# The ScalarEngine's order of work in the phase 1 loop body: attention transposes, payload fills and layernorm scaling

A Trainium2 kernel in raw Bass, reviewed for correctness before it was run.

## The reference

~~~python
import numpy as np
import jax
import jax.numpy as jnp
def _softmax(x, axis=-1):
    return jax.nn.softmax(x, axis=axis)
def _gelu(x):
    return jax.nn.gelu(x, approximate=True)
def _silu(x):
    return jax.nn.silu(x)
def _sigmoid(x):
    return jax.nn.sigmoid(x)
def _layernorm(x, axis=-1, eps=1e-05):
    m = jnp.mean(x, axis=axis, keepdims=True)
    v = jnp.var(x, axis=axis, keepdims=True)
    return (x - m) / jnp.sqrt(v + eps)
def _scatter_add(tgt, idx, src, axis=0):
    return tgt.at[idx].add(src)
def _segment_sum(src, seg, n):
    return jax.ops.segment_sum(src, seg, n)
kernel_name = 'mk_xattn_ffn_d1_seqx_r8_1ece05'
def setup_inputs(seed: int=0):
    np.random.seed(seed)
    _w = jnp.asarray
    def _rec_inputs():
        import jax
        import jax.numpy as jnp
        _rk = jax.random.key(seed)
        x = 7.22e-05 + 1 * jax.random.normal(jax.random.fold_in(_rk, 1), (16, 256, 128), jnp.float32)
        _lenS = 256 - jax.random.randint(jax.random.fold_in(_rk, 7), (16,), 0, max(1, 256 // 4) + 1, jnp.int32)
        _lenS2 = 64 - jax.random.randint(jax.random.fold_in(_rk, 8), (16,), 0, max(1, 64 // 4) + 1, jnp.int32)
        _ctx_768P = jax.random.normal(jax.random.fold_in(_rk, 11), (16, 16, 96), jnp.float32)
        _ctx_768c = jax.random.dirichlet(jax.random.fold_in(_rk, 511), 0.3 * jnp.ones((16,), jnp.float32), (16, 64))
        _ctx_768t = jnp.einsum('bsk,bkd->bsd', _ctx_768c, _ctx_768P)
        _ctx_768t = _ctx_768t * jax.lax.rsqrt(jnp.mean(jnp.square(_ctx_768t)) + 1e-12) * 0.953939
        ctx_768 = -0.000191848 + 0.999787 * (_ctx_768t + 0.3 * jax.random.normal(jax.random.fold_in(_rk, 611), (16, 64, 96), jnp.float32))
        return (x, ctx_768)
    x, ctx_768 = _rec_inputs()
    def _L0_xattn_setup():
        import math
        import jax, jax.numpy as jnp
        import numpy as np
        B, SQ, SKV = (4, 256, 256)
        D_EMBED, D_CROSS, D_ATT, N_HEADS = (128, 96, 128, 16)
        D_HEAD = D_ATT // N_HEADS
        def _split_heads(t):
            b, s, _ = t.shape
            return t.reshape(b, s, N_HEADS, D_HEAD).transpose(0, 2, 1, 3)
        key = jax.random.key(seed)
        ks = jax.random.split(key, 10)
        s_e = 1.0 / math.sqrt(D_EMBED)
        s_c = 1.0 / math.sqrt(D_CROSS)
        s_a = 1.0 / math.sqrt(D_ATT)
        return {'x': jax.random.normal(ks[0], (B, SQ, D_EMBED), jnp.float32), 'y': jax.random.normal(ks[1], (B, SKV, D_CROSS), jnp.float32), 'Wq': jax.random.normal(ks[2], (D_EMBED, D_ATT), jnp.float32) * s_e, 'bq': jax.random.normal(ks[3], (D_ATT,), jnp.float32) * 0.01, 'Wk': jax.random.normal(ks[4], (D_CROSS, D_ATT), jnp.float32) * s_c, 'bk': jax.random.normal(ks[5], (D_ATT,), jnp.float32) * 0.01, 'Wv': jax.random.normal(ks[6], (D_CROSS, D_ATT), jnp.float32) * s_c, 'bv': jax.random.normal(ks[7], (D_ATT,), jnp.float32) * 0.01, 'Wo': jax.random.normal(ks[8], (D_ATT, D_EMBED), jnp.float32) * s_a, 'bo': jax.random.normal(ks[9], (D_EMBED,), jnp.float32) * 0.01}
    _L0_xattn_all = _L0_xattn_setup()
    _L0_xattn_in = {k: v for k, v in _L0_xattn_all.items() if k in ('Wq', 'bq', 'Wk', 'bk', 'Wv', 'bv', 'Wo', 'bo')}
    del _L0_xattn_all
    def _L0_ffn_setup():
        import jax, jax.numpy as jnp
        import numpy as np
        from jax import lax
        HIDDEN = 128
        INTER = 64
        E = 64
        K = 6
        G = 8
        TG = 4
        NSH = 2
        ISH = INTER * NSH
        def _moe_forward(hidden_states, gate_w, gate_bias, eg_w, eu_w, ed_w, sg_w, su_w, sd_w):
            B, S, H = hidden_states.shape
            x = hidden_states.reshape(-1, H)
            T = x.shape[0]
            shared = jax.nn.silu(x @ sg_w.T) * (x @ su_w.T) @ sd_w.T
            logits = x @ gate_w.T
            scores = jax.nn.sigmoid(logits) + gate_bias
            group_scores = scores.reshape(T, G, E // G).max(axis=-1)
            _, sel_groups = lax.top_k(group_scores, TG)
            group_mask = jnp.zeros((T, G), scores.dtype).at[jnp.arange(T)[:, None], sel_groups].set(1.0)
            mask = jnp.repeat(group_mask, E // G, axis=1)
            masked_scores = scores * mask
            topk_w, topk_i = lax.top_k(masked_scores, K)
            topk_w = topk_w / (topk_w.sum(axis=-1, keepdims=True) + 1e-08)
            comb = jnp.zeros((T, E), x.dtype).at[jnp.arange(T)[:, None], topk_i].add(topk_w)
            h = jax.nn.silu(jnp.einsum('th,eih->eti', x, eg_w)) * jnp.einsum('th,eih->eti', x, eu_w)
            routed = jnp.einsum('eti,ehi,te->th', h, ed_w, comb)
            return (shared + routed).reshape(B, S, H)
        key = jax.random.key(seed)
        ks = jax.random.split(key, 9)
        s = 0.02
        return {'hidden_states': jax.random.normal(ks[0], (1, 128, HIDDEN), jnp.float32), 'gate_w': jax.random.normal(ks[1], (E, HIDDEN), jnp.float32) * s, 'gate_bias': jnp.zeros((E,), jnp.float32), 'eg_w': jax.random.normal(ks[2], (E, INTER, HIDDEN), jnp.float32) * s, 'eu_w': jax.random.normal(ks[3], (E, INTER, HIDDEN), jnp.float32) * s, 'ed_w': jax.random.normal(ks[4], (E, HIDDEN, INTER), jnp.float32) * s, 'sg_w': jax.random.normal(ks[5], (ISH, HIDDEN), jnp.float32) * s, 'su_w': jax.random.normal(ks[6], (ISH, HIDDEN), jnp.float32) * s, 'sd_w': jax.random.normal(ks[7], (HIDDEN, ISH), jnp.float32) * s}
    _L0_ffn_all = _L0_ffn_setup()
    _L0_ffn_in = {k: v for k, v in _L0_ffn_all.items() if k in ('gate_w', 'gate_bias', 'eg_w', 'eu_w', 'ed_w', 'sg_w', 'su_w', 'sd_w')}
    del _L0_ffn_all
    return {'x': x, 'ctx_768': ctx_768, 'L0_xattn_Wq': _L0_xattn_in['Wq'], 'L0_xattn_bq': _L0_xattn_in['bq'], 'L0_xattn_Wk': _L0_xattn_in['Wk'], 'L0_xattn_bk': _L0_xattn_in['bk'], 'L0_xattn_Wv': _L0_xattn_in['Wv'], 'L0_xattn_bv': _L0_xattn_in['bv'], 'L0_xattn_Wo': _L0_xattn_in['Wo'], 'L0_xattn_bo': _L0_xattn_in['bo'], 'L0_ffn_gate_w': _L0_ffn_in['gate_w'], 'L0_ffn_gate_bias': _L0_ffn_in['gate_bias'], 'L0_ffn_eg_w': _L0_ffn_in['eg_w'], 'L0_ffn_eu_w': _L0_ffn_in['eu_w'], 'L0_ffn_ed_w': _L0_ffn_in['ed_w'], 'L0_ffn_sg_w': _L0_ffn_in['sg_w'], 'L0_ffn_su_w': _L0_ffn_in['su_w'], 'L0_ffn_sd_w': _L0_ffn_in['sd_w']}
def reference(x, ctx_768, L0_xattn_Wq, L0_xattn_bq, L0_xattn_Wk, L0_xattn_bk, L0_xattn_Wv, L0_xattn_bv, L0_xattn_Wo, L0_xattn_bo, L0_ffn_gate_w, L0_ffn_gate_bias, L0_ffn_eg_w, L0_ffn_eu_w, L0_ffn_ed_w, L0_ffn_sg_w, L0_ffn_su_w, L0_ffn_sd_w):
    import jax
    import jax.numpy as jnp
    def _L0_xattn_ref(x, y, Wq, bq, Wk, bk, Wv, bv, Wo, bo):
        import math
        import jax, jax.numpy as jnp
        import numpy as np
        B, SQ, SKV = (4, 256, 256)
        D_EMBED, D_CROSS, D_ATT, N_HEADS = (128, 96, 128, 16)
        D_HEAD = D_ATT // N_HEADS
        def _split_heads(t):
            b, s, _ = t.shape
            return t.reshape(b, s, N_HEADS, D_HEAD).transpose(0, 2, 1, 3)
        q = _split_heads(x @ Wq + bq)
        k = _split_heads(y @ Wk + bk)
        v = _split_heads(y @ Wv + bv)
        scale = 1.0 / math.sqrt(D_HEAD)
        scores = jnp.einsum('bhqd,bhkd->bhqk', q, k) * scale
        weights = jax.nn.softmax(scores, axis=-1)
        out = jnp.einsum('bhqk,bhkd->bhqd', weights, v)
        out = out.transpose(0, 2, 1, 3).reshape(x.shape[0], x.shape[1], D_ATT)
        return out @ Wo + bo
    def _L0_ffn_ref(hidden_states, gate_w, gate_bias, eg_w, eu_w, ed_w, sg_w, su_w, sd_w):
        import jax, jax.numpy as jnp
        import numpy as np
        from jax import lax
        HIDDEN = 128
        INTER = 64
        E = 64
        K = 6
        G = 8
        TG = 4
        NSH = 2
        ISH = INTER * NSH
        def _moe_forward(hidden_states, gate_w, gate_bias, eg_w, eu_w, ed_w, sg_w, su_w, sd_w):
            B, S, H = hidden_states.shape
            x = hidden_states.reshape(-1, H)
            T = x.shape[0]
            shared = jax.nn.silu(x @ sg_w.T) * (x @ su_w.T) @ sd_w.T
            logits = x @ gate_w.T
            scores = jax.nn.sigmoid(logits) + gate_bias
            group_scores = scores.reshape(T, G, E // G).max(axis=-1)
            _, sel_groups = lax.top_k(group_scores, TG)
            group_mask = jnp.zeros((T, G), scores.dtype).at[jnp.arange(T)[:, None], sel_groups].set(1.0)
            mask = jnp.repeat(group_mask, E // G, axis=1)
            masked_scores = scores * mask
            topk_w, topk_i = lax.top_k(masked_scores, K)
            topk_w = topk_w / (topk_w.sum(axis=-1, keepdims=True) + 1e-08)
            comb = jnp.zeros((T, E), x.dtype).at[jnp.arange(T)[:, None], topk_i].add(topk_w)
            h = jax.nn.silu(jnp.einsum('th,eih->eti', x, eg_w)) * jnp.einsum('th,eih->eti', x, eu_w)
            routed = jnp.einsum('eti,ehi,te->th', h, ed_w, comb)
            return (shared + routed).reshape(B, S, H)
        return _moe_forward(hidden_states, gate_w, gate_bias, eg_w, eu_w, ed_w, sg_w, su_w, sd_w)
    x = x + _L0_xattn_ref(_layernorm(x, axis=-1), ctx_768, L0_xattn_Wq, L0_xattn_bq, L0_xattn_Wk, L0_xattn_bk, L0_xattn_Wv, L0_xattn_bv, L0_xattn_Wo, L0_xattn_bo)
    x = x + _L0_ffn_ref(_layernorm(x, axis=-1), L0_ffn_gate_w, L0_ffn_gate_bias, L0_ffn_eg_w, L0_ffn_eu_w, L0_ffn_ed_w, L0_ffn_sg_w, L0_ffn_su_w, L0_ffn_sd_w)
    return x
_drawn_inputs = setup_inputs
def setup_inputs(seed=0):
    import zlib
    import numpy as np
    out = dict(_drawn_inputs(seed))
    spreads = {'L0_ffn_gate_bias': (0.0, 0.8)}
    factors = {'L0_xattn_bq': 8.0,
     'L0_xattn_bk': 8.0,
     'L0_xattn_bv': 6.351,
     'L0_xattn_bo': 5.77,
     'L0_ffn_gate_w': 8.0,
     'L0_ffn_eg_w': 8.0,
     'L0_ffn_eu_w': 8.0,
     'L0_ffn_ed_w': 8.0,
     'L0_ffn_sg_w': 8.0,
     'L0_ffn_su_w': 8.0,
     'L0_ffn_sd_w': 8.0}
    for name, (base, spread) in spreads.items():
        noise = np.random.default_rng([zlib.crc32(name.encode()), seed]).standard_normal(out[name].shape)
        drawn = base * np.exp(spread * noise) if base else spread * noise
        out[name] = jnp.asarray(drawn.astype(out[name].dtype))
    for name, factor in factors.items():
        out[name] = (out[name] * factor).astype(out[name].dtype)
    return out
~~~

## The kernel before

This version passed the check below.

Parts that the change does not touch are left out, as marked.

~~~python
from contextlib import ExitStack
import numpy as np
import concourse.bass as bass
from concourse import mybir
F32 = mybir.dt.float32
BF16 = mybir.dt.bfloat16
I32 = mybir.dt.int32
U32 = mybir.dt.uint32
ALU = mybir.AluOpType
ACT = mybir.ActivationFunctionType
AX = mybir.AxisListType
P = 128
B = 16
TPB = 2
TOK = TPB * P
KV = 64
D = 128
DC = 96
NH = 16
DH = D // NH
HP = NH // 2
VW = 2 * (DH + 1)
E = 64
INTER = 64
G = 8
TG = 4
TOPK = 6
QUAD = 4
SLOTS = 4
PAGES = E + B * TOK * TOPK // P
NQ = PAGES // QUAD
CODE, EXPERT, WEIGHT = D, D + 1, D + 2
PC = D + 3
FILL = B * TOK * TOPK // P // B
FIRST_FILL = PAGES % FILL
FILLS = PAGES // FILL
FILLS_AHEAD = 1 + (E - FIRST_FILL) // FILL + 1
NO_CODE = 1000000
SCALE = 1.0 / float(np.sqrt(DH))
EPS = 1e-5
BIG = 3.0e38
TAKEN = -1.0e38
ROUTE_STEPS = 20
PLACE_STEPS = 21
NCONST = 9
MADE = 12
def build(nc, x, ctx_rows, wq, bq, wk, bk, wv, bv, wo, bo, gate_w, gate_bias, eg, eu, ed, sg, su, sd, out, pages, results):
    with ExitStack() as ctx:
        def sb(name, shape, dt=F32):
            return ctx.enter_context(nc.sbuf_tensor(name, shape, dt))
        def ps(name, cols):
            return ctx.enter_context(nc.psum_tensor(name, [P, cols], F32))
        def sem(name):
            return ctx.enter_context(nc.semaphore(name))
# ... lines 55 to 263 left out
            def load_quads(i, first):
                for j in range(SLOTS):
                    q = i * SLOTS + j
                    if not first:
                        sp.wait_ge(code_ready, q - SLOTS + 1)
                    sp.dma_start(pg[j][:, :, :], quad_v[bass.ds(q, 1), :, :, :].rearrange(
                        "a p g c -> (a p) g c")).then_inc(page_in[j], 16)
            load_quads(0, True)
            with sp.Fori(1, NQ // SLOTS) as i:
                load_quads(i, False)
            for j in range(SLOTS):
                sp.wait_ge(y_out[j], 16 * QUAD * NQ // SLOTS)
            sp.wait_ge(gu_done, NQ)
            def load_results(i, first):
                for j in range(SLOTS):
                    n = i * SLOTS + j
                    if not first:
                        sp.wait_ge(summed, n - SLOTS + 1)
                    sp.dma_start(ys[j], ys_v[:, bass.ds(n * 2, 2), :, :]).then_inc(ys_in[j], 16)
            load_results(0, True)
            with sp.Fori(1, B // SLOTS) as i:
                load_results(i, False)
            sp.wait_ge(out_done, 16 * B)
        @block.gpsimd
        def _(pool):
            pool.memset(ident[:, :], 0.0).then_inc(zeroed, 1)
            pool.memset(before[:, :], 1.0).then_inc(zeroed, 1)
            pool.memset(head_mask[:, :], 1.0).then_inc(zeroed, 1)
            pool.memset(zeros[:, :], 0.0).then_inc(made, 1)
            pool.memset(eps_s[:, :], EPS).then_inc(made, 1)
            pool.memset(minus_half[:, :], -0.5).then_inc(made, 1)
            pool.memset(grp[:, :, G:], BIG).then_inc(made, 1)
            pool.memset(msk[:, :, E:], BIG).then_inc(made, 1)
            pool.wait_ge(zeroed, 3)
            pool.affine_select(out=ident[:, :], in_=ident[:, :], compare_op=ALU.not_equal, fill=1.0, base=0,
                               pattern=[[-1, P]], channel_multiplier=1).then_inc(made, 1)
            pool.affine_select(out=before[:, :], in_=before[:, :], compare_op=ALU.is_ge, fill=0.0, base=-1,
                               pattern=[[1, P]], channel_multiplier=-1).then_inc(made, 1)
            pool.affine_select(out=head_mask[:, :], in_=head_mask[:, :], compare_op=ALU.is_ge, fill=0.0, base=0,
                               pattern=[[-DH, NH]], channel_multiplier=1).then_inc(halved, 1)
            pool.wait_ge(halved, 1)
            pool.affine_select(out=head_mask[:, :], in_=head_mask[:, :], compare_op=ALU.is_ge, fill=0.0, base=DH - 1,
                               pattern=[[DH, NH]], channel_multiplier=-1).then_inc(made, 1)
            pool.iota(iota_e[:, :], [[1, E]], base=0, channel_multiplier=0,
                      allow_small_or_imprecise_dtypes=True).then_inc(made, 1)
            pool.iota(base2[:, :], [[P, E]], base=2 * P, channel_multiplier=0,
                      allow_small_or_imprecise_dtypes=True).then_inc(made, 1)
            for t in range(TPB):
                pool.iota(payload[t][:, :, CODE].bitcast(I32), [[1, TOPK]], base=t * P * TOPK - TOK * TOPK,
                          channel_multiplier=TOPK).then_inc(made, 1)
            pool.memset(v_all[:, :, :, :], 0.0).then_inc(values_zeroed, 1)
            def inverse_deviations(b, side, first, after):
                part = slice(first, after)
                pool.tensor_tensor(ve[:, part], mv[:, part, 1], eps_s[:, part], ALU.add).then_inc(ve_done, 1)
                pool.wait_ge(ve_done, b + 3)
                pool.tensor_tensor(rstd[side][:, part], ve[:, part], minus_half[:, part], ALU.pow).then_inc(rstd_done, 1)
            def centre(n, dst, part, centred):
                pool.tensor_tensor(dst[:, :, :], xb[:, bass.ds(TPB * n, TPB), :], mv[:, part, 0:1].to_broadcast([P, TPB, D]),
                                   ALU.subtract).then_inc(centred, 1)
            of_x, of_x2 = slice(0, TPB), slice(TPB, 2 * TPB)
            def expand_k(n):
                pool.wait_ge(k_ready, n + 1)
                pool.tensor_tensor(k_exp[:, :, :], k_t[:, :].unsqueeze(1).to_broadcast([P, NH, KV]),
                                   head_mask[:, :].unsqueeze(2).to_broadcast([P, NH, KV]),
                                   ALU.mult).then_inc(kexp_ready, 1)
            def wait_payload(n, t):
                pool.wait_ge(place_ready, TPB * n + t + 1)
                pool.wait_ge(payload_x, TPB * n + t + 1)
                pool.wait_ge(prefilled, 16 * (n + FILLS_AHEAD))
                pool.wait_ge(spared, TPB * n + t)
                pool.tensor_tensor(spare[:, :], zeros[:, 0:1], zeros[:, 0:1], ALU.add).then_inc(spared, 1)
            def scatter(t, ks=range(TOPK)):
                for k in ks:
                    pool.indirect_dma_start(out=pages[:, :], out_offset=bass.IndirectOffsetOnAxis(
                        ap=place_i[t][:, k:k + 1], axis=0), in_=payload[t][:, k, :], in_offset=None,
                        bounds_check=PAGES * P - 1, oob_is_err=False).then_inc(scattered[t], 16)
            def body(b, side):
                s0, s1, s2, so, s3, s4 = stages(b)
                if s3:
                    pool.wait_ge(mv2_done, TPB * (b - 1))
                    if not isinstance(b, int) or b >= 4:
                        pool.wait_ge(payload_x, TPB * (b - 3))
                    centre(b - 2, xn2[side], of_x2, x2c_ready)
                if s0:
                    pool.wait_ge(mv1_done, TPB * (b + 3))
                    pool.wait_ge(xt_done, b + 2)
                if s0 or s3:
                    inverse_deviations(b, side, 0 if s0 else TPB, 2 * TPB if s3 else TPB)
                if s3:
                    pool.wait_ge(rstd_done, b + 3)
                    pool.wait_ge(x2c_ready, b - 1)
                    pool.tensor_tensor(xn2[side][:, :, :], xn2[side][:, :, :],
                                       rstd[side][:, of_x2].unsqueeze(2).to_broadcast([P, TPB, D]), ALU.mult).then_inc(xn2_ready, TPB)
                if s0:
                    centre(b + 2, xn, of_x, xc_ready)
                if s1:
                    expand_k(b + 1)
                if s4:
                    wait_payload(b - 3, 0)
                    scatter(0)
                    wait_payload(b - 3, 1)
                    scatter(1)
            pool.wait_ge(mv1_done, TPB)
            inverse_deviations(-2, 0, 0, TPB)
            centre(0, xn, of_x, xc_ready)
            loop, last = phase1(body)
            with pool.Fori(loop.start, loop.stop, loop.step) as b:
                body(b, 0)
                body(b + 1, 1)
            for b in last:
                body(b, b % 2)
            def quads(i):
                for j in range(SLOTS):
                    q = i * SLOTS + j
                    pool.wait_ge(code_ready, q + 1)
                    pool.wait_ge(y_ready, q + 1)
                    pool.wait_ge(spared, q + TPB * B)
                    pool.tensor_tensor(spare[:, :], zeros[:, 0:1], zeros[:, 0:1], ALU.add).then_inc(spared, 1)
                    for g in range(QUAD):
                        pool.indirect_dma_start(out=results[:, :], out_offset=bass.IndirectOffsetOnAxis(
                            ap=codes[j][:, g:g + 1], axis=0), in_=y_s[j][:, g, :], in_offset=None,
                            bounds_check=B * TOK * TOPK - 1, oob_is_err=False).then_inc(y_out[j], 16)
            with pool.Fori(0, NQ // SLOTS) as i:
                quads(i)
        @block.scalar
        def _(act):
            def copy(dst, src):
                return act.activation(dst, src, ACT.Copy)
            def transposed_x(n):
                act.wait_ge(xt_done, n + 1)
                copy(xn_t[:, :], bank_q[:, 0:TOK]).then_inc(xts_ready, 1)
                copy(ctx_t[:, :], bank_q[0:DC, TOK:TOK + P]).then_inc(xts_ready, 1)
            def evacuate_qk(n):
                act.wait_ge(qkv_done, n + 1)
                act.activation(k_t[:, :], bank_q[:, TOK:TOK + KV], ACT.Identity, bias=bk_s[:, 0:1]).then_inc(k_ready, 1)
                act.activation(q_t[:, :], bank_q[:, 0:TOK], ACT.Identity, bias=bqs_s[:, 0:1], scale=SCALE).then_inc(q_ready, 1)
            def transposed_x2(n):
                act.wait_ge(x2t_done, n + 1)
                copy(x2_t[:, :], bank_r[:, 0:TOK]).then_inc(x2t_ready, 1)
                copy(x_all[:, bass.ds(n * TOK, TOK)], bank_r[:, 0:TOK]).then_inc(x2t_ready, 1)
            def exps(b, j):
                if j == 0:
                    act.wait_ge(shifted, b + 1)
                    act.activation(p_s[:, j, :], p_s[:, j, :], ACT.Exp).then_inc(p_ready, 1)
                else:
                    act.wait_ge(negated, b + 1)
                    for h in range(NH):
                        part = slice(h * KV, (h + 1) * KV)
                        last = act.activation(p_s[:, j, part], bank_s[j][:, part], ACT.Exp, bias=minus_max[:, h:h + 1])
                    last.then_inc(p_ready, 1)
            def copy_pt(b, j):
                act.wait_ge(pt_done, TPB * b + j + 1)
                copy(p_t[:, j, :], bank_s[j][:, :]).then_inc(pt_ready, 1)
            def sigmoid_exp(n):
                act.wait_ge(logit_done, n + 1)
                act.activation(sig[:, :, :].rearrange("p t e -> p (t e)"), bank_r[:, TOK:TOK + TPB * E], ACT.Exp,
                               scale=-1.0).then_inc(sig_ready, 1)
            def scale_x(n, side):
                act.wait_ge(xc_ready, n + 1)
                for t in range(TPB):
                    act.activation(xn[:, t, :], xn[:, t, :], ACT.Identity, scale=rstd[side][:, t:t + 1]).then_inc(xn_ready, 1)
            def copy_ranks(n):
                act.wait_ge(ranks_done, n + 1)
                act.wait_ge(placed, PLACE_STEPS * TPB * n)
                copy(ranks[:, :, :, :].rearrange("p a t e -> p (a t e)"), bank_r[:, 0:TOK]).then_inc(ranks_ready, 1)
            def fill_payload(n, side, t):
                act.wait_ge(xn2_ready, TPB * n + t + 1)
                act.wait_ge(scattered[t], 16 * TOPK * n)
                copy(payload[t][:, :, 0:D], xn2[side][:, t, :].unsqueeze(1).to_broadcast([P, TOPK, D])).then_inc(payload_x, 1)
            def gate_up_weights(w):
                act.wait_ge(wgu_done, w + 2)
                copy(w_gu[:, bass.ds(4 * w, 4), :].rearrange("p e (u i) -> p u e i", u=2),
                     bank_w[:, :].rearrange("p (u e i) -> p u e i", u=2, e=4)).then_inc(wgu_ready, 1)
            def down_weights(w):
                act.wait_ge(wd_done, w + 2)
                for a in range(2):
                    copy(w_d[:, bass.ds(4 * w, 4), :].rearrange("p (j a) h -> p j a h", a=2)[:, :, a, :],
                         bank_w[a * INTER:(a + 1) * INTER, 0:2 * P].rearrange("p (j h) -> p j h", j=2)).then_inc(wd_ready, 1)
            def body(b, side):
                s0, s1, s2, so, s3, s4 = stages(b)
                if s1:
                    transposed_x(b + 1)
                if s4:
                    copy_ranks(b - 3)
                    fill_payload(b - 3, 1 - side, 0)
                if s2:
                    exps(b, 0)
                if s1:
                    evacuate_qk(b + 1)
                if s2:
                    exps(b, 1)
                if s3:
                    transposed_x2(b - 2)
                if so:
                    act.wait_ge(ot_done, b)
                    copy(o_t[:, :], bank_o[:, 0:TOK]).then_inc(ot_ready, 1)
                if s2:
                    copy_pt(b, 0)
                if s3:
                    sigmoid_exp(b - 2)
                if s4:
                    fill_payload(b - 3, 1 - side, 1)
                if s2:
                    copy_pt(b, 1)
                if s0:
                    scale_x(b + 2, side)
                if s2:
                    gate_up_weights(b)
                    down_weights(b)
            act.wait_ge(gwt_done, 1)
            copy(gw_t[:, :], bank_r[:, 0:E]).then_inc(gwt_ready, 1)
            scale_x(0, 0)
            act.wait_ge(dve_made, 2)
            act.wait_ge(const_in, 16 * NCONST)
            act.wait_ge(wgu_done, 1)
            copy(sg_t[:, :], bank_w[:, 0:P]).then_inc(wgu_ready, 1)
            copy(su_t[:, :], bank_w[:, P:2 * P]).then_inc(wgu_ready, 1)
            act.wait_ge(wd_done, 1)
            copy(sd_t[:, :], bank_w[:, 0:P]).then_inc(wd_ready, 2)
            loop, last = phase1(body)
            with act.Fori(loop.start, loop.stop, loop.step) as b:
                body(b, 0)
                body(b + 1, 1)
            for b in last:
                body(b, b % 2)
            def page_x(q, j):
                act.wait_ge(pxt_done, q + 1)
                copy(pxt[j % 2][:, :], xt_ps[j % 2]).then_inc(pxt_ready, 1)
            def page_result(i, j, first):
                act.wait_ge(y_done, i * SLOTS + j + 1)
                if not first:
                    act.wait_ge(y_out[j], 16 * QUAD * i)
                act.wait_ge(code_ready, i * SLOTS + j + 1)
                for g in range(QUAD):
                    scaled = act.activation(y_s[j][:, g, :], bank_o[:, g * D:(g + 1) * D], ACT.Identity,
                                            scale=scales[j][:, g:g + 1])
                scaled.then_inc(y_ready, 1)
            def quads(i, first, last):
                for j in range(SLOTS):
                    q = i * SLOTS + j
                    act.wait_ge(gu_done, q + 1)
                    if not (first and j == 0):
                        act.wait_ge(h_ready, q)
                    act.activation(s_act[:, :, :], gu_ps[j % 2].rearrange("p (g u i) -> p g u i", g=QUAD, u=2)[:, :, 0, :],
                                   ACT.Silu).then_inc(act_ready, 1)
                    if j == 0:
                        act.wait_ge(sh_gate, i + 1)
                        act.activation(sh_act[:, :], bank_r[:, 0:TOK], ACT.Silu).then_inc(sh_silu, 1)
                    if j + 1 < SLOTS:
                        page_x(q + 1, j + 1)
                    elif not last:
                        page_x(q + 1, 0)
                    if j > 0:
                        page_result(i, j - 1, first)
                page_result(i, SLOTS - 1, first)
            act.activation(sh_act[:, 0:1], zeros[:, 0:1], ACT.Silu).then_inc(silu_loaded, 1)
            act.wait_ge(silu_loaded, 1)
            page_x(0, 0)
            quads(0, True, False)
            with act.Fori(1, NQ // SLOTS - 1) as i:
                quads(i, False, False)
            quads(NQ // SLOTS - 1, False, True)
            def store(n):
                act.wait_ge(summed, n + 1)
                act.dma_start(out_v[:, bass.ds(n * TPB, TPB), :], xb[:, bass.ds(n * TPB, TPB), :]).then_inc(out_done, 16)
            with act.Fori(0, B) as n:
                store(n)
        @block.vector
        def _(dve):
            dve.memset(empty[:, :, :], 0.0).then_inc(empty_zeroed, 1)
            dve.wait_ge(empty_zeroed, 1)
            dve.memset(empty[:, :, CODE:CODE + 1].bitcast(I32), NO_CODE).then_inc(empty_ready, 1)
            dve.wait_ge(made, MADE)
            dve.memset(fill[:, :], 0.0)
            dve.memset(ones_h[:, :], 1.0)
            for g in range(QUAD):
                dve.memset(digit[:, g:g + 1], float(E ** g))
            dve.memset(next_page[1][:, :], float(E)).then_inc(dve_made, 1)
            def x_tile(i):
                return xb[:, bass.ds(i, 1), :].rearrange("p t h -> p (t h)")
            def stats(n, t, st, st_done):
                dve.bn_stats(st[:, t, :], x_tile(TPB * n + t)).then_inc(st_done, 1)
            def aggregate(st, mv, mv_done):
                for t in range(TPB):
                    dve.bn_aggr(mv[:, t, :], st[:, t, :]).then_inc(mv_done, 1)
            def maxima(b, j):
                dve.wait_ge(scores_done, TPB * b + j + 1)
                dve.tensor_reduce(mx[:, j, :], bank_s[j][:, :].rearrange("p (h k) -> p h k", k=KV), AX.X,
                                  ALU.max).then_inc(mx_done, 1)
            def shift(b):
                dve.wait_ge(mx_done, TPB * b + 1)
                dve.tensor_tensor(p_s[:, 0, :].rearrange("p (h k) -> p h k", k=KV),
                                  bank_s[0][:, :].rearrange("p (h k) -> p h k", k=KV),
                                  mx[:, 0, :].unsqueeze(2).to_broadcast([P, NH, KV]), ALU.subtract).then_inc(shifted, 1)
            def negate(b):
                dve.wait_ge(mx_done, TPB * (b + 1))
                dve.tensor_scalar(minus_max[:, :], mx[:, 1, :], -1.0, None, ALU.mult).then_inc(negated, 1)
            def routing(n, fillers):
                at = {}
                def chained(name, ins):
                    at[name] = len(at) + 1
                    ins.then_inc(route, 1)
                def after(name):
                    dve.wait_ge(route, n * ROUTE_STEPS + at[name])
                def filler():
                    if fillers:
                        fillers.pop(0)()
                flat = lambda t: t[:, :, :].rearrange("p t e -> p (t e)")
                dve.wait_ge(sig_ready, n + 1)
                chained("one_more", dve.tensor_scalar(flat(sig), flat(sig), 1.0, None, ALU.add))
                filler()
                after("one_more")
                chained("sigmoid", dve.reciprocal(flat(score), flat(sig)))
                filler()
                after("sigmoid")
                chained("score", dve.tensor_tensor(score[:, :, :], score[:, :, :],
                                                   gb_s[:, :].unsqueeze(1).to_broadcast([P, TPB, E]), ALU.add))
                after("score")
                chained("groups", dve.tensor_reduce(grp[:, :, 0:G], score[:, :, :].rearrange("p t (g e) -> p t g e", g=G),
                                                    AX.X, ALU.max))
                after("groups")
                filler()
                for t in range(TPB):
                    chained(("top_groups", t), dve.max(grp_top[:, t, :], grp[:, t, :]))
                filler()
                after(("top_groups", 1))
                filler()
                for t in range(TPB):
                    chained(("kept", t), dve.match_replace(grp_rep[:, t, :], grp_top[:, t, :], grp[:, t, :], -BIG))
                for t in range(TPB):
                    after(("kept", t))
                    chained(("masked", t), dve.scalar_tensor_tensor(
                        out=msk[:, t, 0:E].rearrange("p (g e) -> p g e", g=G),
                        in0=grp_rep[:, t, 0:G].unsqueeze(2).to_broadcast([P, G, E // G]), scalar=TAKEN,
                        in1=score[:, t, :].rearrange("p (g e) -> p g e", g=G), op0=ALU.is_lt, op1=ALU.mult))
                filler()
                after(("masked", 1))
                filler()
                for t in range(TPB):
                    chained(("top", t), dve.max(top[:, t, :], msk[:, t, :]))
                after(("top", 1))
                chained("sum", dve.tensor_reduce(wsum[:, :], top[:, :, 8 - TOPK:8], AX.X, ALU.add))
                for t in range(TPB):
                    chained(("chosen", t), dve.match_replace(msk_rep[:, t, :], top[:, t, :], msk[:, t, :], -BIG))
                    chained(("index", t), dve.max_index(top_at[:, t, :], top[:, t, :], msk[:, t, :]))
                after("sum")
                chained("divisor", dve.tensor_scalar(wsum[:, :], wsum[:, :], 1e-8, None, ALU.add))
                after(("chosen", 1))
                dve.tensor_scalar(chosen[:, :, :], msk_rep[:, :, 0:E], TAKEN, None, ALU.is_lt).then_inc(chosen_ready, 1)
                after("divisor")
                chained("factor", dve.reciprocal(wsum[:, :], wsum[:, :]))
                after("factor")
                chained("weight", dve.tensor_tensor(weight[:, :, :], top[:, :, 8 - TOPK:8],
                                                    wsum[:, :].unsqueeze(2).to_broadcast([P, TPB, TOPK]), ALU.mult))
                assert len(at) == ROUTE_STEPS
            def find_places(n, t, late, between={}):
                at = {}
                base = PLACE_STEPS * (TPB * n + t)
                def chained(name, ins):
                    at[name] = len(at) + 1
                    ins.then_inc(placed, 1)
                    if name in between:
                        between[name]()
                def after(name):
                    dve.wait_ge(placed, base + at[name])
                dve.wait_ge(ranks_ready, n + 1)
                if not (isinstance(n, int) and n == 0 and t == 0):
                    dve.wait_ge(placed, base - TOPK)
                chained("filled_to", dve.tensor_tensor(filled_to[:, :], ranks[:, 1, t, :], fill[:, :], ALU.add))
                chained("rank", dve.tensor_tensor(rank[:, :], ranks[:, 0, t, :], fill[:, :], ALU.add))
                late()
                dve.wait_ge(scattered[t], 16 * TOPK * n)
                chained("expert", dve.tensor_copy(payload[t][:, :, EXPERT].bitcast(U32), top_at[:, t, 8 - TOPK:8]))
                chained("expert_f", dve.tensor_copy(expert_f[t][:, :], top_at[:, t, 8 - TOPK:8]))
                after("filled_to")
                chained("opens", dve.tensor_scalar(opens[:, :], filled_to[:, :], float(P), None, ALU.is_gt))
                chained("weight", dve.tensor_copy(payload[t][:, :, WEIGHT], weight[:, t, :]))
                code = payload[t][:, :, CODE].bitcast(I32)
                chained("code", dve.tensor_scalar(code, code, TOK * TOPK, None, ALU.add))
                after("rank")
                chained("row_here", dve.scalar_tensor_tensor(out=row[:, :], in0=rank[:, :], scalar=-2.0 * P, in1=base2[:, :],
                                                             op0=ALU.add, op1=ALU.add))
                after("opens")
                chained("pages", dve.tensor_tensor_scan(next_page[t][:, :], opens[:, :], zeros[:, :],
                                                        next_page[1 - t][:, E - 1:E], ALU.add, ALU.add))
                chained("fill", dve.scalar_tensor_tensor(out=fill[:, :], in0=opens[:, :], scalar=-float(P),
                                                         in1=filled_to[:, :], op0=ALU.mult, op1=ALU.add))
                after("pages")
                chained("jump", dve.scalar_tensor_tensor(out=jump[:, :], in0=next_page[t][:, :], scalar=float(P),
                                                         in1=base2[:, :], op0=ALU.mult, op1=ALU.subtract))
                after("jump")
                chained("jumped", dve.scalar_tensor_tensor(out=jumped[:, :], in0=rank[:, :], scalar=float(P), in1=jump[:, :],
                                                           op0=ALU.is_ge, op1=ALU.mult))
                chained("move", dve.scalar_tensor_tensor(out=move[:, :], in0=jump[:, :], scalar=float(P), in1=opens[:, :],
                                                         op0=ALU.add, op1=ALU.mult))
                after("jumped")
                chained("row", dve.tensor_tensor(row[:, :], row[:, :], jumped[:, :], ALU.add))
                after("move")
                chained("base2", dve.tensor_tensor(base2[:, :], base2[:, :], move[:, :], ALU.add))
                after("row")
                for k in range(TOPK):
                    chained(("pick", k), dve.scalar_tensor_tensor(
                        out=picked[:, k, :], in0=iota_e[:, :], scalar=expert_f[t][:, k:k + 1], in1=row[:, :],
                        op0=ALU.is_equal, op1=ALU.mult, accum_out=place[t][:, k:k + 1]))
                assert len(at) == PLACE_STEPS
            def places_to_int(n, t):
# ... lines 670 to 692 left out
            def first_stats(n, t):
                if t == 0:
                    dve.wait_ge(mv1_done, TPB * n)
                stats(n, t, st1, st1_done)
            def body(b, side):
                s0, s1, s2, so, s3, s4 = stages(b)
                if s3:
                    dve.wait_ge(x2_done, b - 1)
                if s2:
                    maxima(b, 0)
                if s3:
                    residual_stats(b - 2)
                    dve.wait_ge(st2_done, TPB * (b - 1))
                    dve.wait_ge(rstd_done, b + 2)
                if s0:
                    dve.wait_ge(st1_done, TPB * (b + 3))
                    dve.wait_ge(xc_ready, b + 2)
                if s2:
                    shift(b)
                    maxima(b, 1)
                if s3:
                    aggregate(st2, mv2, mv2_done)
                if s0:
                    aggregate(st1, mv1, mv1_done)
                if s2:
                    negate(b)
                if s4:
# ... lines 720 to 817 left out
        def _(pe):
# ... lines 819 to 832 left out
            def project(n):
# ... lines 834 to 836 left out
                mm(bank_q[:, TOK + KV:TOK + KV + D], ctx_t[:, :], wv_s[:, :]).then_inc(qkv_done, 1)
            def transpose_x2(n, side):
                pe.wait_ge(xn2_ready, TPB * (n + 1))
                pe.wait_ge(ranks_ready, n)
                transposes([bank_r[:, t * P:(t + 1) * P] for t in range(TPB)], [xn2[side][:, t, :] for t in range(TPB)], x2t_done)
            def logits(n):
                pe.wait_ge(x2t_ready, 2 * (n + 1))
# ... lines 844 to 871 left out
            def values(b, j):
# ... lines 873 to 877 left out
                return last
            def body(b, side):
                s0, s1, s2, so, s3, s4 = stages(b)
                if s1:
                    transpose_x(b + 1)
# ... lines 883 to 892 left out
                if s3:
                    transpose_x2(b - 2, side)
                if so:
                    pe.wait_ge(o_ready, b)
                    o_flat = o_s[:, :, :].rearrange("p h d -> p (h d)")
                    transposes([bank_o[:, t * P:(t + 1) * P] for t in range(TPB)],
                               [o_flat[:, t * P:(t + 1) * P] for t in range(TPB)], ot_done)
                if s2:
                    transpose_p(b, 0)
                if s3:
                    logits(b - 2)
                if so:
# ... lines 905 to 909 left out
                    last.then_inc(wo_done, 1)
                if s2:
                    transpose_p(b, 1)
                if s1:
                    scores(b + 1, 0)
                    scores(b + 1, 1)
                if s2:
                    gate_up_weights(b + 1, (0, 1, 2, 3))
                    down_weights(b + 1)
# ... lines 919 to 1003 left out
INPUTS = ["x", "ctx_768", "L0_xattn_Wq", "L0_xattn_bq", "L0_xattn_Wk", "L0_xattn_bk", "L0_xattn_Wv", "L0_xattn_bv",
          "L0_xattn_Wo", "L0_xattn_bo", "L0_ffn_gate_w", "L0_ffn_gate_bias", "L0_ffn_eg_w", "L0_ffn_eu_w",
          "L0_ffn_ed_w", "L0_ffn_sg_w", "L0_ffn_su_w", "L0_ffn_sd_w"]
def kernel(**inputs):
# ... lines 1008 to 1011 left out
    for name in INPUTS:
        a = np.ascontiguousarray(inputs[name])
        arrays[f"in_{name}"] = a
        args.append(nc.dram_tensor(f"in_{name}", a.shape, mybir.dt.from_np(a.dtype), kind="ExternalInput").ap())
    args.append(nc.dram_tensor("out_x", (B, TOK, D), F32, kind="ExternalOutput").ap())
    args.append(nc.dram_tensor("pages", (PAGES * P, PC), F32, kind="Internal").ap())
    args.append(nc.dram_tensor("results", (B * TOK * TOPK, D), F32, kind="Internal").ap())
# ... lines 1019 to 1021 left out
~~~

## The change

The ScalarEngine stream of the pipelined attention and routing loop is rearranged. The second copy of transposed probabilities, `copy_pt(b, 1)`, now comes right after `sigmoid_exp`, so the TensorEngine can go on to the value matmuls sooner. The second payload fill follows it, and the body no longer issues `scale_x(b + 2, side)` ahead of the weight copies. The ScalarEngine's part of each trip becomes shorter, and `scale_x(0, 0)` stays in the prologue.

~~~diff
--- before.py
+++ after.py
@@ -460,14 +460,12 @@
                 if s2:
                     copy_pt(b, 0)
                 if s3:
                     sigmoid_exp(b - 2)
+                if s2:
+                    copy_pt(b, 1)
                 if s4:
                     fill_payload(b - 3, 1 - side, 1)
-                if s2:
-                    copy_pt(b, 1)
-                if s0:
-                    scale_x(b + 2, side)
                 if s2:
                     gate_up_weights(b)
                     down_weights(b)
             act.wait_ge(gwt_done, 1)
~~~

## The check

The check is the build for the chip, then a run in the instruction-level simulator with its race detector on. The run must end, and the outputs must be finite and agree with the reference within bounds. The ways it can end:

A. it passes
B. a data race: two accesses to the same memory (SBUF, PSUM or DRAM) that nothing orders, a PSUM bank conflict among them
C. a semaphore race: a wait that different increments can meet, or an increment or clear that is not ordered with a wait and can change what the wait sees
D. deadlock or hang: instructions wait on each other for ever, whether the build finds the cycle, the simulator stops, or the run times out
E. NaN or inf turns up in an output or on the way
F. wrong values: finite, but they differ from the reference by more than the check allows
G. a read of memory that was never written or still holds another tile's data, or an access out of bounds
H. the build refuses the kernel: no space, an operand or instruction that the hardware rules do not allow, or a check of the builder such as low-precision accumulation
I. the chip stops the program with an error

## The review, before the run

The hunk does two things in the ScalarEngine's `body`. It moves `copy_pt(b, 1)` above `fill_payload(b - 3, 1 - side, 1)`, and it drops the guarded call `scale_x(b + 2, side)`. It is the only hunk, so the call does not reappear on another engine.

**The move of `copy_pt`.**
- It waits for `pt_done >= TPB * b + 2`, which `transpose_p(b, 1)` on the TensorEngine supplies.
- The work ahead of that transpose is `logits(b - 2)`, which needs `x2t_ready`, and the output projection, which consumes `o_t` behind `ot_ready`. Both come from ScalarEngine code placed before the moved line.
- `payload_x` is consumed only by Pool, in `wait_payload` and in the guard of `centre(b - 2, ...)`, and its count per trip is unchanged.
- No new cycle is visible, and `p_t` and `payload[1]` are separate buffers.

**The dropped call.** The buffer `xn` goes through a four-step handoff:
- Pool's `centre(n, xn, of_x, xc_ready)` writes x minus the mean.
- The ScalarEngine's `scale_x(n, side)` waits for `xc_ready >= n + 1`, multiplies in place by `rstd`, and raises `xn_ready` once for each of the two tiles.
- The TensorEngine's `transpose_x(n)` reads `xn` and raises `xt_done`.
- Pool waits `pool.wait_ge(xt_done, b + 2)` before the next `centre`.

`scale_x` is the only visible place that raises `xn_ready`. Its two callers were the prologue, `scale_x(0, 0)`, and the body under `s0`. After the change only the prologue is left, so `xn_ready` stops at 2. In the version before, it reached `TPB * B` = 32.

**The wait side.** The text of `transpose_x` is left out. The earlier version passed the race detector, so the transpose must be ordered after the in-place scaling. `xn_ready` is the signal made for that, just as `transpose_x2` waits `xn2_ready >= TPB * (n + 1)`. Batch n therefore needs `xn_ready` at 2n + 2, or 2n + 1 for its first tile.

**Trips.**
- At b = -1, `transpose_x(0)` needs at most 2 and runs, so `xt_done` becomes 1. Pool passes `xt_done >= 1`, centres batch 1 into `xn`, and `xc_ready` becomes 2. Nobody scales it.
- At b = 0, the TensorEngine reaches `transpose_x(1)`, which needs 3 or 4 while `xn_ready` is 2. It stops there for good.
- The ScalarEngine begins the same trip with `transposed_x(1)`, whose `act.wait_ge(xt_done, n + 1)` asks for 2. `xt_done` stays at 1.
- Pool at b = 0 asks for `xt_done >= 2` before `centre(2, ...)` and stops too.
- The VectorEngine can still do `maxima(0, ...)` and `shift(0)`, since scores of batch 0 were issued at b = -1. It then waits for results that the three stopped engines never produce.

No engine can raise `xn_ready` again, so the run cannot end.

**Could something else show first?**
- A race on `xn` would need `transpose_x(1)` to run unscaled, and its wait prevents that. Pool's overwrite is held by `xt_done`.
- Dropping a reader of `rstd` adds no access, and the second use of each side lies beyond the hang.
- Wrong values need an output, and no output is stored before the stop.
- Shapes, operands and space are unchanged, so the build has nothing to refuse.
- The shifted `copy_pt` and `fill_payload` pair is never reached, because the ScalarEngine stops at the top of b = 0.

The least trusted place is the missing producer of `xn_ready`. If the hidden transpose waited on something else, unscaled layernorm input would give a race or wrong values instead.

Chances: A 2%, B 2%, C 1%, D 92%, E 0.5%, F 2%, G 0%, H 0.5%, I 0%.

Forecast: D

## The result

The version deadlocked.

~~~text
DeadlockException: Deadlock detected!
simulate(): machine quiescent with 24 timeline(s) still parked — deadlock:
  core 0 I-1088: parked on SemWait { wait: SyncWait { sync_type: semaphore, id: 127, ant_name: Some("xt_done"), wait_mode: sem_ge_imm, wait_value: Some(2), wait_reg: None }, receive_overhead_ns: 8 }
  core 0 I-1089: parked on DeviceAcquire { device: Engine { engine: Activation, component: WAIT_STAGE }, role: OTHER, parts: DeviceParts { mask: 65535, mode: 0 } }
  core 0 I-1091: parked on DeviceAcquire { device: Engine { engine: Activation, component: WAIT_STAGE }, role: OTHER, parts: DeviceParts { mask: 65535, mode: 0 } }
  core 0 I-1093: parked on DeviceAcquire { device: Engine { engine: Activation, component: WAIT_STAGE }, role: OTHER, parts: DeviceParts { mask: 65535, mode: 0 } }
  core 0 I-1094: parked on DeviceAcquire { device: Engine { engine: Activation, component: WAIT_STAGE }, role: OTHER, parts: DeviceParts { mask: 65535, mode: 0 } }
  core 0 I-1096: parked on DeviceAcquire { device: Engine { engine: Activation, component: WAIT_STAGE }, role: OTHER, parts: DeviceParts { mask: 65535, mode: 0 } }
  core 0 I-1097: parked on DeviceAcquire { device: Engine { engine: Activation, component: WAIT_STAGE }, role: OTHER, parts: DeviceParts { mask: 65535, mode: 0 } }
  core 0 I-1098: parked on DeviceAcquire { device: Engine { engine: Activation, component: WAIT_STAGE }, role: OTHER, parts: DeviceParts { mask: 65535, mode: 0 } }
  core 0 I-1099: parked on DeviceAcquire { device: Engine { engine: Activation, component: WAIT_STAGE }, role: OTHER, parts: DeviceParts { mask: 65535, mode: 0 } }
  core 0 I-1103: parked on DeviceAcquire { device: Engine { engine: Activation, component: ISSUE_QUEUE }, role: OTHER, parts: DeviceParts { mask: 65535, mode: 0 } }
  core 0 I-1928: parked on SemWait { wait: SyncWait { sync_type: semaphore, id: 131, ant_name: Some("q_ready"), wait_mode: sem_ge_imm, wait_value: Some(2), wait_reg: None }, receive_overhead_ns: 7 }
  core 0 I-1930: parked on DeviceAcquire { device: Engine { engine: DVE, component: WAIT_STAGE }, role: OTHER, parts: DeviceParts { mask: 65535, mode: 0 } }
  core 0 I-1932: parked on DeviceAcquire { device: Engine { engine: DVE, component: WAIT_STAGE }, role: OTHER, parts: DeviceParts { mask: 65535, mode: 0 } }
  core 0 I-1935: parked on DeviceAcquire { device: Engine { engine: DVE, component: WAIT_STAGE }, role: OTHER, parts: DeviceParts { mask: 65535, mode: 0 } }
  core 0 I-313: parked on SemWait { wait: SyncWai
~~~

## The repair

A later version passed the same check. Against the failing version:

~~~diff
--- before.py
+++ after.py
@@ -451,26 +451,28 @@
                 if s1:
                     evacuate_qk(b + 1)
                 if s2:
                     exps(b, 1)
                 if s3:
                     transposed_x2(b - 2)
                 if so:
                     act.wait_ge(ot_done, b)
                     copy(o_t[:, :], bank_o[:, 0:TOK]).then_inc(ot_ready, 1)
-                if s2:
-                    copy_pt(b, 0)
                 if s3:
                     sigmoid_exp(b - 2)
                 if s2:
-                    copy_pt(b, 1)
+                    copy_pt(b, 0)
                 if s4:
                     fill_payload(b - 3, 1 - side, 1)
+                if s2:
+                    copy_pt(b, 1)
+                if s0:
+                    scale_x(b + 2, side)
                 if s2:
                     gate_up_weights(b)
                     down_weights(b)
             act.wait_ge(gwt_done, 1)
             copy(gw_t[:, :], bank_r[:, 0:E]).then_inc(gwt_ready, 1)
             scale_x(0, 0)
             act.wait_ge(dve_made, 2)
             act.wait_ge(const_in, 16 * NCONST)
             act.wait_ge(wgu_done, 1)
~~~

## Which parts matter

Each of these was run through the same check:

- only the part of the repair at lines 460 to 461 (from `if s2:`) of the failing version: deadlocked, as before
- only the part of the repair at lines 465 to 468 (from `copy_pt(b, 1)`) of the failing version: failed with a data race ("RaceCondition: Single-core race (core 0) / WRITE(p_t) without proper synchronization with prior op WRITE(p_t) which is Activation instruction #34, but this WRITE is only synchronized with Activation instructions through #15. / Prior Instruction I-1116 : ACT Activation wait:S[pt_done]>=1 out=[dt.float32@p_t_set:[[2048, 128], [1, 1024]]] in=[dt.float32@bank_s0_set:[[1024, 128], [1, 1024]], 0, 1, 0] func=ActivationFunctionType.Copy  update:S[pt_ready]++1")

## Why

The fault is the removal of two lines from the ScalarEngine's `body`: `if s0:` and `scale_x(b + 2, side)`. Inside `scale_x`, each of the two tiles ends in `.then_inc(xn_ready, 1)`, the only increment of `xn_ready` in the code shown. With the loop call gone, the prologue's `scale_x(0, 0)` is the only caller, so `xn_ready` stays at 2.

Code order on the ScalarEngine:
- The dropped `scale_x(1, side)` stood near the end of trip b = -1.
- `transposed_x(1)` is the first call of trip b = 0 and waits `act.wait_ge(xt_done, n + 1)`, which is 2.

Code order on the TensorEngine: `transpose_x(b + 1)` is the first call of its trip. For b = 0 it is the step that raises `xt_done` to 2.

So the ScalarEngine at b = 0 waits for the TensorEngine's transpose of batch 1. That transpose waits for a scaling of batch 1 that no engine issues any more. This is a missing producer rather than two engines each holding what the other needs.

The tool agrees. I-1088 is parked on `xt_done` with `wait_value: Some(2)`, an immediate. In `transposed_x` this means n = 1, hence b = 0. The Activation instructions printed after it are held behind it, waiting for the wait stage or, for I-1103, the issue queue. I-1928 waits for `q_ready` at 2. That value comes from `evacuate_qk(1)`, which follows `transposed_x(1)` in the same ScalarEngine trip. I-1930, I-1932 and I-1935 wait for the DVE wait stage behind it; the last entry, I-313, is cut off.

In the repair, the lines that cure the hang are the added `if s0:` and `scale_x(b + 2, side)`. They restore the producer; they do not weaken any wait. The repair also moves `copy_pt(b, 0)` below `sigmoid_exp(b - 2)` and `copy_pt(b, 1)` back below the second payload fill. Neither move supplies `xn_ready`.

The runs of parts:
- Lines 460 to 461 alone delete the first `copy_pt(b, 0)` and restore no scaling. That run deadlocked as before.
- Lines 465 to 468 alone bring back `scale_x`, but they also put a second `copy_pt(b, 0)` after the untouched first one. The prior write that the message prints, I-1116, waits `pt_done` at 1, which in `TPB * b + j + 1` is b = 0, j = 0, and it reads `bank_s0`. The race is therefore between two copies of the same half into `p_t`, an artefact of applying half the repair. It lies past `transposed_x(1)` in ScalarEngine order, so the original stop was gone.

The runs do not separate the restored call from moving `copy_pt(b, 1)` back, since both are in lines 465 to 468. The code does: the ScalarEngine stops at the head of b = 0, ahead of any `copy_pt` of that trip. A smaller repair to try would put the two `scale_x` lines back after the fill and leave the new order alone; it was not run.

Three things are not settled. The wait inside `transpose_x` is left out, so its use of `xn_ready` is inferred from `transpose_x2` and from the earlier passing version. `stages` and `phase1` are left out too; that b = -1 is a trip with `s0` set is read from the prologue and the wait values. The tool text is cut off before the TensorEngine and Pool waits can be identified.

## On a chip

On the same reading of the hidden `transpose_x`, the fault would hang a chip as well, because no instruction left in the code shown raises `xn_ready` past 2 and timing cannot change that. The Trainium skill, "Debugging Trainium Hangs", lists unsatisfiable semaphore waits as a cause of kernel hangs, and such a run ends when the execute timeout expires. No chip run is shown.

## The review in hindsight

The forecast of D was right and the named cause holds. The deciding step was to list the callers of `scale_x` and count: "After the change only the prologue is left, so `xn_ready` stops at 2." The next step placed the stop in the trip b = 0, where "`act.wait_ge(xt_done, n + 1)` asks for 2". That is the wait printed for I-1088.

The review also named the missing producer of `xn_ready` as its least trusted place, and it gave the alternative outcome if the hidden transpose waited on something else.

One step on Pool was left unsaid. The review has it stop on `xt_done >= 2`; in code order Pool first meets `pool.wait_ge(mv1_done, TPB * (b + 3))`, which asks for 6 at b = 0. No `q_ready` wait stands before `aggregate(st1, mv1, mv1_done)` in the printed part of the VectorEngine's trip, so if I-1928 belongs to b = 0 that count was supplied and Pool does come to the `xt_done` wait. The printed tool text does not reach Pool. The forecast does not depend on it.

The VectorEngine's stop was left as a general remark; the tool names `q_ready` at 2, which follows from `evacuate_qk(1)` never being reached.

## What to carry to other kernels

When a change reorders calls inside a pipelined loop, compare the set of calls before and after, not only their order. For every call that disappears, list the semaphores it raises, count the increments that remain, and compare them with the highest value any wait asks for. A prologue call of the same function can carry the first batch and put the stop one trip later. When half of a reordering is tested alone, look for a call that now stands twice before reading its failure as a second fault.
